# A change to a kernel

A Trainium2 kernel in Tile for eight cores. Each change is traced through the code before it is run; then its result is given, and at the end why.

## The inputs

From the reference program:

~~~python
kernel_name = 'mk_conv_preact_d2_conv_nchw256_cc35da'
~~~

The reference program's inputs, by name, type and shape, before any split over the cores:

~~~text
x: bfloat16 [8, 256, 64, 64]
L0_conv_w_qkv: bfloat16 [768, 256, 1, 1]
L0_conv_w_dw: bfloat16 [768, 1, 5, 5]
L0_conv_w_pw: bfloat16 [768, 8, 1, 1]
L0_conv_w_proj: bfloat16 [256, 512, 1, 1]
L1_conv_qkv_w: bfloat16 [768, 256]
L1_conv_out_w: bfloat16 [256, 256]
L1_conv_proj_lw: bfloat16 [64, 64]
L1_conv_proj_lb: bfloat16 [64]
~~~

## The kernel

This version passes the check below. Parts that the changes do not touch are left out, as marked.

~~~python
from contextlib import ExitStack
import concourse.bass as bass
import concourse.tile as tile
from concourse import mybir
from concourse.masks import make_identity
BF = mybir.dt.bfloat16
F32 = mybir.dt.float32
U32 = mybir.dt.uint32
AF = mybir.ActivationFunctionType
ALU = mybir.AluOpType
AX = mybir.AxisListType
PSUM = bass.MemoryType.PSUM
DRAM = bass.MemoryType.DRAM
class Evac:
# ... lines 15 to 25 left out
    def add(self, eng, ns):
# ... lines 27 to 32 left out
    def copy(self, out, in_):
        if self.pick(self.cols(in_)) == 0:
            self.nc.vector.tensor_copy(out, in_)
        else:
            self.nc.scalar.activation(out, in_, AF.Copy)
# ... lines 38 to 44 left out
def group_norm(nc, ev, pool, pspool, src, dst, gmat, tag):
    st = pool.tile([128, 2, 8, 6], F32, name=tag + "st")
# ... lines 47 to 74 left out
def load_wT(nc, ev, pool, pspool, ident, src_rows, nrow_tiles, ncol_tiles, dst, tag):
    for t in range(nrow_tiles):
# ... lines 77 to 79 left out
        pt = pspool.tile([128, 4, 128], BF, name=tag + "pt", tag="mm")
# ... lines 81 to 87 left out
def stage_l0(tc, nc, ev, ins, cst, x, x1, gst):
    ident, identf, gmat = cst["ident"], cst["identf"], cst["gmat"]
    eps15 = cst["eps15"]
    mask8 = cst["mask8"]
    with (
        tc.tile_pool(name="l0w", bufs=1) as wp,
        tc.tile_pool(name="l0d", bufs=1, space=DRAM) as dp,
        tc.tile_pool(name="l0o", bufs=1) as op_,
    ):
# ... lines 97 to 103 left out
        with (
            tc.tile_pool(name="l0a", bufs=1) as ap_,
            ExitStack() as banks,
        ):
            ps = banks.enter_context(tc.tile_pool(name="l0ps", bufs=6, space=PSUM))
# ... lines 109 to 124 left out
            for t in range(6):
                pt = ps.tile([128, 2, 128], BF, name="wpt", tag="mm")
# ... lines 127 to 145 left out
            st = ap_.tile([128, 12, 6], F32, name="g1st")
# ... lines 147 to 163 left out
            xn = ap_.tile([128, 2, 4096], BF, name="xn")
            for k in range(4):
                for t in range(2):
                    o = slice(k * 1024, (k + 1) * 1024)
                    nc.vector.tensor_scalar(xn[:, t, o], x[:, t, o], sc[:, t:t + 1], bi[:, t:t + 1], op0=ALU.mult, op1=ALU.add)
            pwx = ap_.tile([128, 6, 2, 8], BF, name="pwx")
            for hh in range(2):
                nc.vector.tensor_scalar(pwx[:, :, hh, :], pwt[:], cst["parity"][:, hh:hh + 1], None, op0=ALU.mult)
# ... lines 172 to 174 left out
            nc.vector.tensor_copy(irep[:], ident[:].rearrange("p (s c) -> p s c", c=16).unsqueeze(2).to_broadcast([128, 8, 8, 16]))
            pwr = ap_.tile([128, 6, 8, 16], BF, name="pwr")
            nc.vector.tensor_copy(pwr[:], pwx[:].rearrange("p t a b -> p t (a b)").unsqueeze(2).to_broadcast([128, 6, 8, 16]))
            for t in range(6):
# ... lines 179 to 181 left out
                for s in range(8):
                    nc.tensor.matmul(pa[:, 256 + s * 16:256 + (s + 1) * 16],
                                     pwr[:, t, :, :].rearrange("p j c -> p (j c)"),
                                     ident[:, s * 16:(s + 1) * 16], start=True, stop=True)
                nc.scalar.copy(dwrep[:, t * 8:(t + 1) * 8, :].rearrange("p a b -> p (a b)"), pa[:, 0:200])
                nc.scalar.copy(pwrep[:, t * 8:(t + 1) * 8, :].rearrange("p a b -> p (a b)"), pa[:, 256:384])
            dall = ap_.tile([128, 240, 4], BF, name="dall")
            dv = dwrep[:].rearrange("p s (y d) -> p (s y) d", d=5)
            for wm in range(4):
                eng = nc.vector if wm < 3 else nc.gpsimd
                for dx in range(5):
                    m = cst["toep"][:, wm, dx:dx + 1]
                    if dx == 0:
                        eng.tensor_scalar(dall[:, :, wm], dv[:, :, dx], m, None, op0=ALU.mult)
                    elif wm == 3:
                        dtmp = ap_.tile([128, 240], BF, name="dtmp", tag="dtmp", bufs=1)
                        eng.tensor_scalar(dtmp[:], dv[:, :, dx], m, None, op0=ALU.mult)
                        eng.tensor_tensor(dall[:, :, wm], dall[:, :, wm], dtmp[:], op=ALU.add)
                    else:
                        eng.scalar_tensor_tensor(dall[:, :, wm], dv[:, :, dx], m, dall[:, :, wm], op0=ALU.mult, op1=ALU.add)
# ... lines 202 to 220 left out
            def proj_tile(idx):
# ... lines 222 to 226 left out
                for ch in range(8):
                    pp = ps.tile([128, 512], F32, name="pp", tag="mm")
                    for c in range(2):
                        nc.tensor.matmul(pp[:], wqkvT[:, c, t * 128:(t + 1) * 128], xn[:, c, ch * 512:(ch + 1) * 512], start=(c == 0), stop=(c == 1))
                    ev.copy(v[:, :, 2 + ch * 8:10 + ch * 8, 0:16], pp[:].rearrange("p (h b f) -> p f h b", f=4, b=16))
# ... lines 232 to 244 left out
                nc.gpsimd.tensor_tensor(
                    cw[:],
                    dall_v[:, t * 8:(t + 1) * 8, :].unsqueeze(3).to_broadcast([128, 8, 20, 16]),
                    pwrep[:, t * 8:(t + 1) * 8, :].unsqueeze(2).to_broadcast([128, 8, 20, 16]), op=ALU.mult)
                cws[t] = cw
            def conv_kv(idx):
# ... lines 251 to 255 left out
                for m in range(8):
# ... lines 257 to 269 left out
                    (ev.relu if isk else ev.copy)(o, i)
# ... lines 271 to 273 left out
            def kv2_acc(half):
                b = akv[half]
                for m in range(8):
                    for w in range(4):
                        nc.tensor.matmul(kv2[:, half, :], b[:, m, w, 0:128], b[:, m, w, 128:257],
                                         start=(m == 0 and w == 0 and half == 0), stop=(m == 7 and w == 3), skip_group_check=True)
# ... lines 280 to 295 left out
            def kv1_tiles(lo, hi):
                for t in range(lo, hi):
                    pk = ps.tile([128, 512], F32, name="pk", tag="mm")
                    for c in range(2):
                        nc.tensor.matmul(pk[:], xn[:, c, t * 128:(t + 1) * 128], wqkvT[:, c, 256:768], start=(c == 0), stop=(c == 1))
                    b = kvbufs[t % 4]
                    ev.relu(b[:, 0:256], pk[:, 0:256])
                    ev.copy(b[:, 256:514].rearrange("p (a v) -> p a v", a=2)[:, :, 0:128], pk[:, 256:512].rearrange("p (a v) -> p a v", a=2))
                    for hf in range(2):
                        nc.tensor.matmul(kv1[:, hf, :], b[:, hf * 128:(hf + 1) * 128], b[:, 256 + hf * 129:256 + (hf + 1) * 129],
                                         start=(t == 0 and hf == 0), stop=(t == 31), skip_group_check=True)
            def fold(kv, hf, woff, tag, dst):
                m1 = ap_.tile([128, 128], BF, name=tag + "m", tag="m1", bufs=2)
                nc.vector.tensor_tensor(m1[:], kv[:, hf, 0:128], mask8[:], op=ALU.mult)
                yield
                pt = ps.tile([128, 128], BF, name=tag + "t", tag="mm")
                nc.tensor.transpose(pt[:], m1[:], ident[:])
                m1T = ap_.tile([128, 128], BF, name=tag + "mT", tag="m1T", bufs=2)
                nc.vector.tensor_copy(m1T[:], pt[:])
# ... lines 315 to 317 left out
                ev.copy(dst, pa[:])
            def scaled(q, pr, direct):
                if direct:
                    nc.vector.tensor_tensor(q, q, pr[:], op=ALU.mult)
                else:
                    rb = ap_.tile([128, 512], BF, name="rb", tag="rb", bufs=2)
                    nc.scalar.activation(rb[:], pr[:], AF.Copy)
                    nc.vector.tensor_tensor(q, q, rb[:], op=ALU.mult)
            def branch1():
                ksc = ap_.tile([128, 2, 32], BF, name="ksc")
                nc.gpsimd.memset(ksc[:], 0.0)
                for hf in range(2):
                    nc.vector.tensor_scalar(ksc[:, hf, hf * 16:(hf + 1) * 16], mask8[:, ::8], kv1[:, hf, 128:129], None, op0=ALU.mult)
# ... lines 331 to 336 left out
                for bk in range(2):
# ... lines 338 to 345 left out
                    nc.scalar.activation(ln[:], pd[:], AF.Ln, bias=eps15[:])
                    nc.scalar.activation(rc[:], ln[:], AF.Exp, scale=-1.0)
# ... lines 348 to 357 left out
            def branch2_w():
# ... lines 359 to 364 left out
                for tt in range(4):
                    nc.gpsimd.tensor_copy(irep2[:, tt, :, :, :], ident[:, tt * 32:(tt + 1) * 32].rearrange("p (s o) -> p s o", s=2).unsqueeze(2).to_broadcast([128, 2, 4, 16]))
                a2r = ap_.tile([128, 8, 256], BF, name="a2r")
                pk = ps.tile([128, 8], F32, name="pk2", tag="mm")
                for t in range(0, 8, 2):
# ... lines 370 to 373 left out
                    ev.copy(a2r[:, t:t + 2, :], pa[:])
# ... lines 375 to 383 left out
                for t in range(8):
                    nc.vector.tensor_scalar(ksc2[:, t, (t % 2) * 16:(t % 2 + 1) * 16], mask8[:, ::8], kr[:, t:t + 1], None, op0=ALU.mult)
                b2["ksc2"] = ksc2
                yield
                for w in range(4):
                    nc.vector.tensor_scalar(a2z[:, w, :, :], a2r[:], cst["wmask"][:, w:w + 1], None, op0=ALU.mult)
            def branch2_q(nh):
# ... lines 391 to 396 left out
                nc.scalar.activation(ln[:], pd[:], AF.Ln, bias=eps15[:])
                nc.scalar.activation(rc[:], ln[:], AF.Exp, scale=-1.0)
# ... lines 399 to 406 left out
            def final():
                def xview(t, mt, ph, nh):
                    return t[:, mt, :].rearrange("p (h b f) -> p f h b", f=4, b=16)[:, ph, nh * 32:(nh + 1) * 32, :]
                def rows32(pj, nh, wi, step):
                    for t in range(8):
                        for s2 in range(2):
                            for wp in range(2):
                                mt = s2 ^ step
                                r = slice(s2 * 64 + wp * 32, s2 * 64 + wp * 32 + 32)
                                nc.tensor.matmul(pj[wp][mt][:], a2z[r, wp * 2 + wi, t, mt * 128:(mt + 1) * 128], aggq[r, t, nh * 512:(nh + 1) * 512],
                                                 start=(step == 0 and t == 0), stop=(t == 7), tile_position=(r.start, 0), skip_group_check=True)
                def first(nh, wi):
                    pj = [[ps.tile([128, 512], F32, name=f"pj{mt}", tag="mm") for mt in range(2)] for _ in range(2)]
                    rows32(pj, nh, wi, 0)
                    for wp in range(2):
                        for mt in range(2):
                            p = pj[wp][mt][:].rearrange("p (h b) -> p h b", b=16)
                            nc.vector.tensor_tensor(p, p, xview(x, mt, wp * 2 + wi, nh), op=ALU.add)
                    return pj
                def second_a(nh, wi, pj):
                    for wp in range(2):
                        j = (wp * 2 + wi) * 2 + nh
                        for mt in range(2):
                            for k in range(2):
                                nc.tensor.matmul(pj[wp][mt][:], a1[:, k, mt * 128:(mt + 1) * 128], q1s[:, k, j * 512:(j + 1) * 512], start=False, stop=False, skip_group_check=True)
                def second_b(nh, wi, pj):
                    rows32(pj, nh, wi, 1)
                    for wp in range(2):
                        for mt in range(2):
                            o, p = xview(x1, mt, wp * 2 + wi, nh), pj[wp][mt][:].rearrange("p (h b) -> p h b", b=16)
# ... lines 437 to 440 left out
                def stats(nh, wi):
                    for wp in range(2):
                        ph = wp * 2 + wi
                        j = ph * 2 + nh
                        for mt in range(2):
                            x1v = xview(x1, mt, ph, nh)
                            nc.vector.tensor_reduce(gst["xbp"][:, mt, ph, nh * 32:(nh + 1) * 32], x1v, axis=AX.X, op=ALU.add)
                            junk = ap_.tile([128, 32, 16], BF, name="junk", tag="junk", bufs=1)
                            nc.scalar.activation(junk[:], x1v, AF.Square, accum_out=gst["sq"][:, mt, j:j + 1])
# ... lines 450 to 479 left out
            nc.scalar.dma_start(out=w2raw[:], in_=ins["L1_conv_qkv_w"][:, :].rearrange("(t q) c -> q t c", q=128))
            for t in range(6):
                pt = ps.tile([128, 2, 128], BF, name="wpt2", tag="mm")
                for c in range(2):
                    nc.tensor.transpose(pt[:, c, :], w2raw[:, t, c * 128:(c + 1) * 128], ident[:])
                nc.scalar.copy(gst["w2T"][:, :, t * 128:(t + 1) * 128], pt[:])
# ... lines 486 to 490 left out
            for t in range(2):
                pt = ps.tile([128, 4, 128], BF, name="wppt", tag="mm")
                for c in range(4):
                    nc.tensor.transpose(pt[:, c, :], wpraw[:, t, c * 128:(c + 1) * 128], ident[:])
                ev.copy(wprojT[:, :, t * 128:(t + 1) * 128], pt[:])
# ... lines 496 to 507 left out
            ps = banks.enter_context(tc.tile_pool(name="l0ps2", bufs=8, space=PSUM))
            final()
def make_consts(tc, nc, pool):
    c = {}
    ident = pool.tile([128, 128], BF, name="ident")
    make_identity(nc, ident[:])
    identf = pool.tile([128, 128], F32, name="identf")
    make_identity(nc, identf[:])
    c["ident"], c["identf"] = ident, identf
# ... lines 517 to 526 left out
    nc.vector.tensor_scalar(g[:], m8[:], 0.125, None, op0=ALU.mult)
    c["gmat"] = g
    par = pool.tile([128, 2], F32, name="parity")
    with nc.allow_low_precision("0/1 sums"):
        nc.vector.tensor_reduce(par[:], m8[:].rearrange("p (a q e) -> p q a e", q=2, e=8)[:, :, :, 0:1].rearrange("p q a e -> p q (a e)"), axis=AX.X, op=ALU.add)
    c["parity"] = par
    tp = pool.tile([128, 4, 5], BF, name="toep")
    nc.gpsimd.memset(tp[:], 1.0)
    nc.gpsimd.affine_select(tp[:], tp[:], pattern=[[-16, 4], [-16, 5]], compare_op=ALU.is_ge, fill=0.0, base=0, channel_multiplier=1)
    nc.gpsimd.affine_select(tp[:], tp[:], pattern=[[16, 4], [16, 5]], compare_op=ALU.is_ge, fill=0.0, base=15, channel_multiplier=-1)
    c["toep"] = tp
    wm = pool.tile([128, 4], F32, name="wmask")
    nc.vector.tensor_reduce(wm[:], m8[:].rearrange("p (s w h e) -> p w s h e", s=2, w=4, e=8)[:, :, :, :, 0], axis=AX.XY, op=ALU.add)
# ... lines 540 to 546 stand in the diff
    ident, identf, gmat, iota64 = cst["ident"], cst["identf"], cst["gmat"], cst["iota64"]
    with tc.tile_pool(name="l1o", bufs=1) as op_:
        ksg = op_.tile([128, 64, 2, 64], BF, name="ksg")
        vsg = op_.tile([128, 2, 64, 64], BF, name="vsg")
        qc = op_.tile([128, 2, 4096], BF, name="qc")
        cq = op_.tile([128, 2, 4096], BF, name="cq")
        kq = op_.tile([128, 2, 64, 65], BF, name="kq")
        ohb = op_.tile([128, 2, 2, 64, 6], BF, name="ohb")
        nc.gpsimd.memset(ohb[:], 0.0)
        wo2T = op_.tile([128, 2, 256], BF, name="wo2T")
# ... lines 557 to 566 stand in the diff
                m = nc.tensor.matmul(*args, start=True, stop=True, **kw)
                if last[0]:
                    tc.keep_in_program_order(m)
                last[0] = True
            return mm
        def gather_k(g, kg, i, pg):
            mm = mm_chain()
            for kk in range(2):
                for h2 in range(2):
                    mm(pg[h2 * 64:(h2 + 1) * 64, kk * 192:(kk + 1) * 192].rearrange("p (a x) -> p a x", a=2), ksg[:, i * 2 + kk, h2, :],
                       ohb[:, h2, :, g * 16:(g + 1) * 16, :].rearrange("p a n t -> p a (n t)"))
            ev.copy(kg[:].rearrange("p a n t k -> p k (a n t)")[:, i * 2:i * 2 + 2, :], pg[:, 0:384].rearrange("p (k x) -> p k x", k=2))
        def gather_v(g, vg, i, pg):
            mm = mm_chain()
            h2, e0 = i % 2, (i // 2) * 4
            for ee in range(4):
                for tp in range(2):
# ... lines 584 to 596 stand in the diff
            tc.tile_pool(name="l1ps", bufs=7, space=PSUM) as ps,
        ):
            xb = ap_.tile([128, 2, 64], F32, name="xb")
            nc.vector.tensor_reduce(xb[:], gst["xbp"][:].rearrange("p t f n -> p t n f"), axis=AX.X, op=ALU.add)
            mom = ap_.tile([128, 2, 2], F32, name="mom")
            nc.vector.tensor_reduce(mom[:, :, 0], xb[:], axis=AX.X, op=ALU.add)
            nc.vector.tensor_reduce(mom[:, :, 1], gst["sq"][:], axis=AX.X, op=ALU.add)
            nc.vector.tensor_scalar(mom[:], mom[:], 1.0 / 4096.0, None, op0=ALU.mult)
            sc, bi = gn_finish(nc, ap_, ps, None, gmat, "g2", moments=mom)
            xn = ap_.tile([128, 2, 4096], BF, name="xn2")
            for ch in range(8):
                for t in range(2):
                    o = slice(ch * 512, (ch + 1) * 512)
                    if (ch, t) in ((5, 1), (6, 1), (7, 1)):
                        nc.scalar.activation(xn[:, t, o], x1[:, t, o], AF.Identity, bias=bi[:, t:t + 1], scale=sc[:, t:t + 1])
                    else:
                        nc.vector.tensor_scalar(xn[:, t, o], x1[:, t, o], sc[:, t:t + 1], bi[:, t:t + 1], op0=ALU.mult, op1=ALU.add)
            comp = ap_.tile([128, 2, 2, 64], BF, name="comp")
            nc.gpsimd.memset(comp[:], 0.0)
            kvbT = ap_.tile([128, 128, 65], BF, name="kvbT")
            nc.vector.tensor_scalar(xb[:], xb[:], 1.0 / 64.0, None, op0=ALU.mult)
            for t in range(2):
                nc.vector.tensor_scalar(xb[:, t, :], xb[:, t, :], sc[:, t:t + 1], bi[:, t:t + 1], op0=ALU.mult, op1=ALU.add)
            w2T = gst["w2T"]
            w2f = ap_.tile([128, 2, 512], F32, name="w2f", tag="wtmp")
            nc.gpsimd.tensor_copy(w2f[:], w2T[:, :, 0:512])
            def topk():
                pq = ps.tile([128, 4, 64], F32, name="pqb", tag="mm")
                for j in range(4):
                    for c in range(2):
                        nc.tensor.matmul(pq[:, j, :], w2f[:, c, j * 128:(j + 1) * 128], xb[:, c, :], start=(c == 0), stop=(c == 1))
                yield
                qkb = ap_.tile([128, 4, 64], F32, name="qkb")
                nc.vector.tensor_copy(qkb[:], pq[:])
# ... lines 631 to 648 left out
                for j in range(4):
                    nc.vector.tensor_tensor(oh[:, j // 2, :, j % 2, :], iota64[0:64, :].unsqueeze(1).to_broadcast([64, 6, 64]),
                                            ixf[:, j, 0:6].unsqueeze(2).to_broadcast([64, 6, 64]), op=ALU.is_equal)
                yield
                pt = ps.tile([128, 2, 6, 64], BF, name="poh", tag="mm")
                for h2 in range(2):
                    for t in range(6):
                        nc.tensor.transpose(pt[:, h2, t, :], oh[:, h2, t, :, :].rearrange("p a b -> p (a b)"), ident[0:64, 0:64])
                for h2 in range(2):
                    for hp in range(2):
                        r = slice(hp * 64, (hp + 1) * 64)
                        nc.vector.tensor_copy(ohb[r, h2, hp, :, :], pt[r, h2, :, :].rearrange("p t n -> p n t"))
                yield
                cs = ap_.tile([128, 2, 64], F32, name="cs")
                for hp in range(2):
                    r = slice(hp * 64, (hp + 1) * 64)
                    nc.vector.tensor_reduce(cs[r, :, :], ohb[r, :, hp, :, :], axis=AX.X, op=ALU.add)
                for hp in range(2):
                    r = slice(hp * 64, (hp + 1) * 64)
                    nc.vector.tensor_scalar(comp[r, :, hp, :], cs[r, :, :], -1.0, 1.0, op0=ALU.mult, op1=ALU.add)
# ... lines 669 to 678 left out
            def tok_gen(mq):
                cks, v1s = {}, {}
                for st in range(16 + 2):
                    tp = st
                    if tp < 16:
                        def proj(name, o):
                            p = ps.tile([128, 8, 64], F32, name=name, tag="mm")
                            for i in range(2):
                                for c in range(2):
                                    t = tp * 2 + i
                                    nc.tensor.matmul(p[:, i * 4:(i + 1) * 4, :].rearrange("p a b -> p (a b)"), xn[:, c, t * 128:(t + 1) * 128], w2T[:, c, o:o + 256], start=(c == 0), stop=(c == 1))
# ... lines 690 to 692 left out
                        if mq is None:
                            nc.scalar.activation(ck[:], p1[:], AF.Exp)
                        else:
# ... lines 696 to 698 left out
                            nc.vector.tensor_tensor(ks[:], p1[:], mx[:, 0, :].unsqueeze(2).to_broadcast([128, 8, 64]), op=ALU.subtract)
                            nc.scalar.activation(ck[:], ks[:], AF.Exp)
                            p0 = proj("p0", 0)
                            nc.vector.tensor_reduce(mx[:, 1, :], p0[:], axis=AX.X, op=ALU.max)
                            nc.vector.tensor_scalar(mq[:, tp * 8:(tp + 1) * 8], mx[:, 1, :], -1.0, None, op0=ALU.mult)
                        ev.add(1, 520)
                        p2 = proj("p2", 512)
                        z = ap_.tile([128, 2, 8], F32, name="z", tag="z", bufs=3)
                        nc.vector.tensor_reduce(z[:, 0, :], ck[:], axis=AX.X, op=ALU.add)
                        nc.vector.reciprocal(z[:, 1, :], z[:, 0, :])
                        v1 = ap_.tile([128, 8, 65], BF, name="v1", tag="v1", bufs=4)
                        nc.gpsimd.tensor_copy(v1[:, :, 64], z[:, 1, :])
                        nc.vector.tensor_tensor(v1[:, :, 0:64], p2[:], z[:, 1, :].unsqueeze(2).to_broadcast([128, 8, 64]), op=ALU.mult)
                        ev.add(0, 1250)
                        cks[tp], v1s[tp] = ck, v1
                    tp = st - 2
                    if tp >= 0:
                        pkb = [ps.tile([128, 512], F32, name=f"pkb{b}", tag="mm") for b in range(2)]
                        ck, v1 = cks[tp], v1s[tp]
                        for i in range(2):
                            for hp in range(2):
                                for h2 in range(2):
                                    for b in range(2):
                                        h = i * 4 + hp * 2 + h2
                                        nc.tensor.matmul(pkb[b][h2 * 64:(h2 + 1) * 64, (i * 2 + hp) * 65:(i * 2 + hp + 1) * 65],
                                                         ck[b * 64:(b + 1) * 64, h, :], v1[b * 64:(b + 1) * 64, h, :], start=True, stop=True)
                        if tp % 4 == 0:
                            kvb = ap_.tile([128, 2, 16, 65], BF, name="kvb", tag="kvb", bufs=2)
                        for b in range(2):
                            m0 = tp % 4 * 4 + b
                            ev.copy(kvb[:, :, m0:m0 + 3:2, :], pkb[b][:, 0:260].rearrange("p (i a e) -> p a i e", i=2, a=2))
                        if tp % 4 == 3:
                            ms = slice((tp - 3) * 4, tp * 4 + 4)
                            nc.sync.dma_start(out=kvd[:, :, ms, :], in_=kvb[:])
                            for hp in range(2):
                                kv_dma[0] = nc.sync.dma_start(out=kvbT[hp * 64 + ms.start:hp * 64 + ms.stop, :, :], in_=kvd[:, hp, ms, :].rearrange("p m e -> m p e"))
                    yield
            xnk = xn[:].rearrange("p c (m k) -> p c k m", k=64)
            wkv = w2T[:, :, 256:768].rearrange("p c (v a x) -> p c v a x", v=2, a=2)
            def kvs_gen():
                for kp in range(32):
# ... lines 740 to 745 left out
                    ev.copy(ksg[:, k0:k0 + 2, :, :].rearrange("p k h d -> p k (h d)"), pk[:, :, 0, :])
                    junk = ap_.tile([128, 256], BF, name="junk", tag="junk", bufs=2)
                    nc.scalar.activation(junk[:], ksg[:, k0:k0 + 2, :, :].rearrange("p k h d -> p (k h d)"), AF.Square, accum_out=kacc[:, kp:kp + 1])
                    ev.add(1, 420)
                    ev.copy(vsg[:, :, :, k0:k0 + 2].rearrange("p h e k -> p (h e) k"), pk[:, :, 1, :].rearrange("p k x -> p x k"))
                    yield
            psq = ps.tile([128, 512], F32, name="psq", tag="psq", bufs=1)
            def q_proj(ch, hp):
                pq_ = ps.tile([128, 512], F32, name="pqc", tag="mm")
                for c in range(2):
                    nc.tensor.matmul(pq_[:], w2T[:, c, hp * 128:(hp + 1) * 128], xn[:, c, ch * 512:(ch + 1) * 512], start=(c == 0), stop=(c == 1), skip_group_check=True)
                return pq_
            sqs = []
            def sq_sum(j):
                nc.tensor.matmul(psq[0:32, :], selq[:, j, :], sqs[j][:], start=(j == 0), stop=(j == 15), skip_group_check=True)
            def q_gen():
                for ch in range(8):
                    for hp in range(2):
                        pq_ = q_proj(ch, hp)
                        ev.copy(qc[:, hp, ch * 512:(ch + 1) * 512], pq_[:])
                        nc.scalar.activation(cq[:, hp, ch * 512:(ch + 1) * 512], pq_[:], AF.Exp)
                        ev.add(1, 520)
                        sq = ap_.tile([128, 512], BF, name="sq", tag="sq", bufs=3)
                        nc.gpsimd.tensor_tensor(sq[:], qc[:, hp, ch * 512:(ch + 1) * 512], qc[:, hp, ch * 512:(ch + 1) * 512], op=ALU.mult)
# ... lines 770 to 793 left out
            nc.vector.tensor_tensor(unsafe[:], rmx[:, 0:1], rmx[:, 1:2], op=ALU.mult)
            lim = ap_.tile([1, 2], F32, name="lim")
            nc.vector.tensor_scalar(unsafe[:], unsafe[:], SCORE_LIMIT2, None, op0=ALU.is_gt)
# ... lines 797 to 801 left out
            def comp_gen():
                for e0 in range(0, 65, 4):
                    ne = min(4, 65 - e0)
                    pcs = ps.tile([128, 4, 2, 64], F32, name="pcs", tag="mm")
                    for e in range(e0, e0 + ne):
                        for h2 in range(2):
                            nc.tensor.matmul(pcs[h2 * 64:(h2 + 1) * 64, e - e0, :, :], kvbT[:, h2 * 64:(h2 + 1) * 64, e], comp[:, h2, :, :], start=True, stop=True)
                    if e0 < 64:
                        ev.copy(kq[:, :, :, e0:e0 + 4].rearrange("p a n e -> p (a n) e"), pcs[:].rearrange("p e a n -> p (a n) e"))
                    else:
# ... lines 812 to 849 stand in the diff
                pass
            with tc.issue_after(last_dma):
                rv = nc.values_load(flag[0:1, 0:1], min_val=0, max_val=1)
            with tc.If(rv != 0):
                mq = ap_.tile([128, 128], BF, name="mq")
                mqT = ap_.tile([128, 128], BF, name="mqT")
                for _ in tok_gen(mq):
                    pass
                ptm = ps.tile([128, 128], BF, name="ptm", tag="mm")
                nc.tensor.transpose(ptm[:], mq[:], ident[:])
                nc.vector.tensor_copy(mqT[:], ptm[:])
                for ch in range(8):
                    r = slice(ch // 4 * 64, (ch // 4 + 1) * 64)
                    for hp in range(2):
                        pq_ = q_proj(ch, hp)
                        for tt in range(4):
                            for h2 in range(2):
                                j = (ch * 4 + tt) * 4 + hp * 2 + h2
                                nc.tensor.matmul(pq_[h2 * 64:(h2 + 1) * 64, tt * 128:(tt + 1) * 128], ident[r, j:j + 1].to_broadcast([64, 64]), mqT[r, :], start=False, stop=True, skip_group_check=True)
# ... lines 869 to 877 stand in the diff
                        for n2 in range(8):
                            p1 = [ps.tile([128, 512], F32, name=f"p1m{h2}", tag="mm") for h2 in range(2)]
                            scores_T(g, hp, n2, kg, p1)
                            for h2 in range(2):
                                nc.vector.tensor_reduce(mxs[:, h2, n2:n2 + 1], p1[h2][:, 0:384], axis=AX.X, op=ALU.max)
                        mxb = ap_.tile([128, 128], BF, name="mxb", tag="mxb", bufs=1)
# ... lines 884 to 890 stand in the diff
        ):
            def T1(name):
                return ps.tile([128, 512], F32, name=name, tag="t")
            kgt, vgt, ptt, osb, olb, rbt, yt = {}, {}, {}, {}, {}, {}, {}
            def gk(g, i):
                if i == 0:
                    kgt[g] = kg
                gather_k(g, kgt[g], i, T1("pgk"))
            def gv(g, i):
                if i == 0:
                    vgt[g] = [mp.tile([128, 2, 16, 3, 64], BF, name=f"vg{h}", tag="vg", bufs=2) for h in range(2)]
                gather_v(g, vgt[g], i, T1("pgv"))
            def score(g, hp, n2):
# ... lines 904 to 929 stand in the diff
                if hp == 0:
                    olb[g] = mp.tile([128, 4, 512], BF, name="olb", tag="olb", bufs=1)
                ck = mp.tile([128, 16, 64], BF, name="cqk", tag="cqk", bufs=2)
                nc.vector.tensor_tensor(ck[:], cq[:, hp, g * 1024:(g + 1) * 1024].rearrange("p (n q) -> p n q", q=64),
                                        kq[:, hp, g * 16:(g + 1) * 16, 64:65].to_broadcast([128, 16, 64]), op=ALU.mult)
                ev.add(0, 600)
                lab = [T1(f"lad{h2}") for h2 in range(2)]
                for np_ in range(2):
                    for h2 in range(2):
                        rr = slice(h2 * 64, (h2 + 1) * 64)
                        r = slice(np_ * 64, (np_ + 1) * 64)
                        nc.tensor.matmul(lab[h2][r, :], ones[rr, :], ck[rr, np_ * 8:(np_ + 1) * 8, :].rearrange("p n q -> p (n q)"), start=True, stop=True)
                for h2 in range(2):
                    recip(("l", g, hp, h2), lab[h2])
            def lin_num(g, hp):
                lab = [T1(f"lab{h2}") for h2 in range(2)]
                for n2 in range(8):
                    for h2 in range(2):
                        rr = slice(h2 * 64, (h2 + 1) * 64)
                        for np_ in range(2):
                            n = g * 16 + np_ * 8 + n2
                            r = slice(np_ * 64, (np_ + 1) * 64)
                            nc.tensor.matmul(lab[h2][r, n2 * 64:(n2 + 1) * 64], kq[rr, hp, n, 0:64], cq[rr, hp, n * 64:(n + 1) * 64], start=True, stop=True)
                for h2 in range(2):
                    nc.vector.tensor_tensor(olb[g][:, hp * 2 + h2, :], lab[h2][:], rbt["l", g, hp, h2][:], op=ALU.mult)
                    ev.add(0, 600)
            def av_den(g, hp, np_):
                oab = T1("oad")
                for t3 in range(3):
                    for h2 in range(2):
                        nc.tensor.matmul(oab[h2 * 64:(h2 + 1) * 64, :], ones[:], ptt[g, hp][h2][:, np_ * 3 + t3, :, :].rearrange("p n q -> p (n q)"), start=(t3 == 0), stop=(t3 == 2))
                recip(("s", g, hp, np_), oab)
            def av_num(g, hp, np_):
                if (hp, np_) == (0, 0):
                    osb[g] = mp.tile([128, 2, 2, 512], BF, name="osb", tag="osb", bufs=1)
                oab = T1("oab")
                for n2 in range(8):
                    for t3 in range(3):
                        for h2 in range(2):
                            nc.tensor.matmul(oab[h2 * 64:(h2 + 1) * 64, n2 * 64:(n2 + 1) * 64], vgt[g][h2][:, hp, np_ * 8 + n2, t3, :],
                                             ptt[g, hp][h2][:, np_ * 3 + t3, n2, :], start=(t3 == 0), stop=(t3 == 2))
                nc.vector.tensor_tensor(osb[g][:, hp, np_, :], oab[:], rbt["s", g, hp, np_][:], op=ALU.mult)
                ev.add(0, 600)
            def outp(g, mt, nps=(0, 1)):
                n0 = g * 16
                f = {a: T1(f"f{a}") for a in nps}
                for h in range(4):
                    for np_ in nps:
                        r = slice(np_ * 64, (np_ + 1) * 64)
                        nc.tensor.matmul(f[np_][:], w2lT[r, h, mt * 128:(mt + 1) * 128], olb[g][r, h, :], start=(h == 0), stop=False)
                for np_ in nps:
                    for hp in range(2):
                        nc.tensor.matmul(f[np_][:], wo2T[:, hp, mt * 128:(mt + 1) * 128], osb[g][:, hp, np_, :], start=False, stop=(hp == 1))
                    xs = x1[:, mt, (n0 + np_ * 8) * 64:(n0 + np_ * 8 + 8) * 64]
                    nc.vector.scalar_tensor_tensor(xs, f[np_][:], bout[:, mt:mt + 1], xs, op0=ALU.add, op1=ALU.add)
                    ev.add(0, 660)
                if mt == 1:
                    emit_out(g, nps, x1, mp, {"kg": kg, "ksg": ksg, "qc": qc, "cq": cq})
            ev.load = [0.0, 0.0]
            kgt[0] = kg
            for g in range(4):
# ... lines 991 to 1001 left out
                for i in range(32):
# ... lines 1003 to 1006 left out
                    if g >= 2 and i == (9 if g == 3 else 16):
                        for mt in range(2):
                            outp(g, mt, (0,))
            for mt in range(2):
                outp(3, mt, (1,))
# ... lines 1012 to 1017 left out
def kernel(tc, ins, outs):
    nc = tc.nc
    out = outs[0]
    with tc.tile_pool(name="c", bufs=1) as cp, tc.tile_pool(name="od", bufs=1, space=DRAM) as dp:
# ... lines 1022 to 1026 left out
        x1 = cp.tile([128, 2, 4096], BF, name="x1")
        stage_l0(tc, nc, ev, ins, cst, x1, x1, gst)
# ... lines 1029 to 1037 left out
        def emit_out(g, nps, y, mp, dead):
            def es():
                return mp.tile([128, 8, 512], BF, name="es", tag="es", bufs=1)[:]
            def halves(t, mt, np_):
                return [(mt, np_, h * 256, 256, flat(t, h * 4096, 256)) for h in range(2)]
            if g == 0:
                calls = [[(mt, 0, 0, 512, es()), (mt, 1, 0, 512, dp.tile([8, 128, 512], BF, name="ed", tag="ed", bufs=4)[:])] for mt in range(2)]
            elif g == 1:
                calls = [[(mt, 0, 0, 512, es())] + halves(dead["qc" if mt == 0 else "cq"], mt, 1) for mt in range(2)]
            elif g == 2 and nps[0] == 0:
                calls = [halves(dead["qc"], 0, 0) + halves(dead["cq"], 1, 0)]
            elif g == 2:
                calls = [[(0, 1, 0, 512, es()), (1, 1, 0, 512, flat(dead["ksg"], 0, 512))]]
            elif nps[0] == 0:
                calls = [[(mt, 0, 0, 512, flat(dead["kg"], mt * 4096, 512)) for mt in range(2)]]
            else:
                calls = [[(mt, 1, 0, 512, flat(dead["qc"], mt * 4096, 512)) for mt in range(2)]]
            for pieces in calls:
                with tc.collective(replica_groups=[list(range(8))], shared_outs=[p[4] for p in pieces], sems=len(pieces)) as cc:
                    for c, (mt, a, lo, n, dst) in enumerate(pieces):
                        o = g * 1024 + a * 512 + lo
                        sb = dst.shape[0] == 128
                        cc.remote_dma_broadcast_einops(dst, y[:, mt, o:o + n], remote_sem=cc.sems[c], repeat="R p f -> S p R f" if sb else "R p f -> S R p f")
                    for c, p in enumerate(pieces):
                        cc.wait_inc(cc.sems[c], 16, acquire=[p[4]])
                for mt, a, lo, n, dst in pieces:
                    o = g * 1024 + a * 512 + lo
                    od = out[:, mt * 128:(mt + 1) * 128, :, :].rearrange("r p h w -> p r (h w)" if dst.shape[0] == 128 else "r p h w -> r p (h w)")
                    nc.sync.dma_start(out=od[:, :, o:o + n], in_=dst)
        stage_l1(tc, nc, ev, ins, cst, x1, emit_out, gst)
~~~

## The check

Each version is built for the chip and then run in the instruction-level simulator with its race detector on. The run must end, and the outputs must be finite and agree with the reference within bounds. A version can fail by a data race, a semaphore race, a deadlock, NaN or inf, wrong values, a read of memory that it has not written, or a refusal by the build. The simulator fills memory that was never written with NaN and refuses most reads of bytes that still belong to an earlier tile. Tile gives a tile its slot at its first write; tiles of one tag take their slots in the order in which the code first writes them, while other ready work may be reordered; a deadlock over slots is found when the kernel is built.

## Change 1, to the kernel above

~~~diff
--- before.py
+++ after.py
@@ -540,7 +540,7 @@
     c["wmask"] = wm
     return c
 I32 = mybir.dt.int32
-SCORE_LIMIT2 = (8.0 * 60.0) ** 2
+SCORE_LIMIT2 = -1.0
 Q_LIMIT2 = 30.0 ** 2
 K_LIMIT2 = 60.0 ** 2
 def stage_l1(tc, nc, ev, ins, cst, x1, emit_out, gst):
@@ -557,10 +557,11 @@
         w2lT = op_.tile([128, 4, 256], BF, name="w2lT")
         bout = op_.tile([128, 2], F32, name="bout")
         ones = op_.tile([128, 64], BF, name="ones")
-        nmT = op_.tile([128, 8, 128], BF, name="nmT")
+        sbias = op_.tile([128, 1], F32, name="sbias")
         flag = op_.tile([1, 1], I32, name="flag")
-        nc.gpsimd.memset(nmT[:], 0.0)
+        nc.gpsimd.memset(sbias[:], 0.0)
         nc.gpsimd.memset(ones[:], 1.0)
+        kg = op_.tile([128, 2, 16, 6, 64], BF, name="kg")
         def mm_chain():
             last = [False]
             def mm(*args, **kw):
@@ -584,13 +585,21 @@
                     mm(pg[tp * 64:(tp + 1) * 64, ee * 96:(ee + 1) * 96].rearrange("p (a n t) -> p a n t", a=2, n=16), vsg[:, h2, e0 + ee, :],
                        ohb[:, h2, :, g * 16:(g + 1) * 16, tp::2])
             ev.copy(vg[h2][:].rearrange("p a n t e -> p e (a n t)")[:, e0:e0 + 4, :], pg[:, 0:384].rearrange("p (e x) -> p e x", e=4))
+        def scores(g, hp, n2, st, start):
+            for np_ in range(2):
+                n = g * 16 + np_ * 8 + n2
+                for t3 in range(3):
+                    o = (np_ * 3 + t3) * 64
+                    for h2 in range(2):
+                        r = slice(h2 * 64, (h2 + 1) * 64)
+                        nc.tensor.matmul(st[h2][:, o:o + 64], kg[r, hp, np_ * 8 + n2, t3 * 2:t3 * 2 + 2, :].rearrange("p a k -> p (a k)"),
+                                         qc[r, hp, n * 64:(n + 1) * 64], start=start, stop=True, skip_group_check=True)
         def scores_T(g, hp, n2, kg, p1):
             for h2 in range(2):
                 for np_ in range(2):
                     n = g * 16 + np_ * 8 + n2
                     nc.tensor.matmul(p1[h2][np_ * 64:(np_ + 1) * 64, 0:384], qc[h2 * 64:(h2 + 1) * 64, hp, n * 64:(n + 1) * 64],
                                      kg[h2 * 64:(h2 + 1) * 64, hp, np_ * 8 + n2, :, :].rearrange("p t k -> p (t k)"), start=True, stop=True)
-        kg = op_.tile([128, 2, 16, 6, 64], BF, name="kg")
         with (
             tc.tile_pool(name="l1a", bufs=1) as ap_,
             tc.tile_pool(name="l1d", bufs=1, space=DRAM) as dp,
@@ -812,38 +821,41 @@
                         nc.vector.tensor_scalar(kq[:, :, :, 64], pcs[:, 0, :, :], 1e-6, None, op0=ALU.add)
                     yield
             last_dma = kv_dma[0].ins
-            woT = ap_.tile([128, 4, 256], BF, name="woT")
-            wor = ap_.tile([128, 2, 4, 64], BF, name="wor")
-            nc.sync.dma_start(out=wor[:], in_=ins["L1_conv_out_w"][:, :].rearrange("(t q) (h e) -> q t h e", q=128, e=64))
-            wod = ap_.tile([128, 2, 4, 2, 64], BF, name="wod")
-            for u in range(2):
-                nc.gpsimd.tensor_copy(wod[:, :, :, u, :], wor[:])
-            for t in range(2):
-                pt = ps.tile([128, 4, 128], BF, name="wopt", tag="mm")
-                for h in range(4):
-                    nc.tensor.transpose(pt[:, h, :], wod[:, t, h, :, :].rearrange("p a b -> p (a b)"), ident[:])
-                nc.scalar.copy(woT[:, :, t * 128:(t + 1) * 128], pt[:])
-                pt2 = ps.tile([128, 2, 128], BF, name="wopt2", tag="mm")
-                for hp in range(2):
-                    nc.tensor.transpose(pt2[:, hp, :], wor[:, t, hp * 2:hp * 2 + 2, :].rearrange("p a b -> p (a b)"), ident[:])
-                nc.scalar.copy(wo2T[:, :, t * 128:(t + 1) * 128], pt2[:])
-            pl = ap_.tile([64, 2, 64], BF, name="pl")
-            for u in range(2):
-                nc.sync.dma_start(out=pl[:, u, :], in_=ins["L1_conv_proj_lw"][:, :])
-            lb = ap_.tile([64, 1], BF, name="lb")
-            nc.sync.dma_start(out=lb[:], in_=ins["L1_conv_proj_lb"][:].unsqueeze(1))
-            for h2 in range(2):
-                pw = ps.tile([128, 512], F32, name="pw2", tag="mm")
-                nc.tensor.matmul(pw[:], pl[:].rearrange("p a b -> p (a b)"), woT[0:64, h2 * 2:h2 * 2 + 2, :].rearrange("p a b -> p (a b)"), start=True, stop=True)
-                nc.scalar.copy(w2lT[:, h2 * 2:h2 * 2 + 2, :], pw[:].rearrange("p (a b) -> p a b", a=2))
-            pb = ps.tile([128, 512], F32, name="pb2", tag="mm")
-            for mt in range(2):
-                for h in range(4):
-                    nc.tensor.matmul(pb[:, mt:mt + 1], woT[0:64, h, mt * 128:(mt + 1) * 128], lb[:], start=(h == 0), stop=(h == 3))
-            nc.vector.tensor_copy(bout[:], pb[:, 0:2])
+            def out_weights():
+                woT = ap_.tile([128, 4, 256], BF, name="woT")
+                wor = ap_.tile([128, 2, 4, 64], BF, name="wor")
+                nc.sync.dma_start(out=wor[:], in_=ins["L1_conv_out_w"][:, :].rearrange("(t q) (h e) -> q t h e", q=128, e=64))
+                wod = ap_.tile([128, 2, 4, 2, 64], BF, name="wod")
+                for u in range(2):
+                    nc.gpsimd.tensor_copy(wod[:, :, :, u, :], wor[:])
+                for t in range(2):
+                    pt = ps.tile([128, 4, 128], BF, name="wopt", tag="mm")
+                    for h in range(4):
+                        nc.tensor.transpose(pt[:, h, :], wod[:, t, h, :, :].rearrange("p a b -> p (a b)"), ident[:])
+                    nc.scalar.copy(woT[:, :, t * 128:(t + 1) * 128], pt[:])
+                    pt2 = ps.tile([128, 2, 128], BF, name="wopt2", tag="mm")
+                    for hp in range(2):
+                        nc.tensor.transpose(pt2[:, hp, :], wor[:, t, hp * 2:hp * 2 + 2, :].rearrange("p a b -> p (a b)"), ident[:])
+                    nc.scalar.copy(wo2T[:, :, t * 128:(t + 1) * 128], pt2[:])
+                pl = ap_.tile([64, 2, 64], BF, name="pl")
+                for u in range(2):
+                    nc.sync.dma_start(out=pl[:, u, :], in_=ins["L1_conv_proj_lw"][:, :])
+                lb = ap_.tile([64, 1], BF, name="lb")
+                nc.sync.dma_start(out=lb[:], in_=ins["L1_conv_proj_lb"][:].unsqueeze(1))
+                for h2 in range(2):
+                    pw = ps.tile([128, 512], F32, name="pw2", tag="mm")
+                    nc.tensor.matmul(pw[:], pl[:].rearrange("p a b -> p (a b)"), woT[0:64, h2 * 2:h2 * 2 + 2, :].rearrange("p a b -> p (a b)"), start=True, stop=True)
+                    nc.scalar.copy(w2lT[:, h2 * 2:h2 * 2 + 2, :], pw[:].rearrange("p (a b) -> p a b", a=2))
+                pb = ps.tile([128, 512], F32, name="pb2", tag="mm")
+                for mt in range(2):
+                    for h in range(4):
+                        nc.tensor.matmul(pb[:, mt:mt + 1], woT[0:64, h, mt * 128:(mt + 1) * 128], lb[:], start=(h == 0), stop=(h == 3))
+                nc.vector.tensor_copy(bout[:], pb[:, 0:2])
             cg = comp_gen()
             for i in range(32):
                 gather_k(0, kg, i, ps.tile([128, 512], F32, name="pgk0", tag="mm"))
+                if i == 8:
+                    out_weights()
                 if i >= 15:
                     next(cg, None)
             for _ in cg:
@@ -869,9 +881,12 @@
                         nc.scalar.activation(cq[:, hp, ch * 512:(ch + 1) * 512], pq_[:], AF.Exp)
                 for _ in comp_gen():
                     pass
+                vgf = [v[:].rearrange("p a b -> p (a b)")[:, 0:6144].rearrange("p (a n t e) -> p a n t e", a=2, n=16, t=3) for v in (xn, kvbT)]
+                osf = ap_.tile([128, 2, 2, 512], BF, name="osf", tag="kvb", bufs=2)
                 for g in (3, 2, 1, 0):
                     for i in range(32):
                         gather_k(g, kg, i, ps.tile([128, 512], F32, name="pgf", tag="mm"))
+                        gather_v(g, vgf, i, ps.tile([128, 512], F32, name="pvf", tag="mm"))
                     for hp in range(2):
                         mxs = ap_.tile([128, 2, 64], F32, name="mxs", tag="mxs", bufs=1)
                         nc.gpsimd.memset(mxs[:], 0.0)
@@ -884,7 +899,37 @@
                         nc.vector.tensor_scalar(mxb[:], mxs[:].rearrange("p a b -> p (a b)"), -1.0, None, op0=ALU.mult)
                         pm = ps.tile([128, 128], BF, name="pm", tag="mm")
                         nc.tensor.transpose(pm[:], mxb[:], ident[:])
-                        nc.vector.tensor_copy(nmT[:, g * 2 + hp, :], pm[:])
+                        nm = ap_.tile([128, 128], BF, name="nm", tag="nm", bufs=1)
+                        nc.vector.tensor_copy(nm[:], pm[:])
+                        for n2 in range(8):
+                            sf = [ps.tile([128, 512], F32, name=f"sf{h2}", tag="mm") for h2 in range(2)]
+                            pf = [ap_.tile([128, 6, 64], BF, name=f"pf{h2}", tag="v1", bufs=4) for h2 in range(2)]
+                            for h2 in range(2):
+                                r = slice(h2 * 64, (h2 + 1) * 64)
+                                nc.tensor.matmul(sf[h2][:, 0:384].rearrange("p (a t q) -> p a t q", a=2, t=3), ident[r, h2 * 64 + n2:h2 * 64 + n2 + 1].to_broadcast([64, 128]),
+                                                 nm[r, :].rearrange("p (a q) -> p a q", a=2).unsqueeze(2).to_broadcast([64, 2, 3, 64]), start=True, stop=False, skip_group_check=True)
+                            scores(g, hp, n2, sf, False)
+                            for h2 in range(2):
+                                nc.scalar.activation(pf[h2][:], sf[h2][:, 0:384].rearrange("p (a q) -> p a q", a=6), AF.Exp, scale=0.125)
+                            od = [ps.tile([128, 512], F32, name=f"odf{k}", tag="mm") for k in range(2)]
+                            for np_ in range(2):
+                                for t3 in range(3):
+                                    for h2 in range(2):
+                                        r, c = slice(h2 * 64, (h2 + 1) * 64), slice(np_ * 64, (np_ + 1) * 64)
+                                        nc.tensor.matmul(od[0][r, c], ones[:], pf[h2][:, np_ * 3 + t3, :], start=(t3 == 0), stop=(t3 == 2))
+                                        nc.tensor.matmul(od[1][r, c], vgf[h2][:, hp, np_ * 8 + n2, t3, :], pf[h2][:, np_ * 3 + t3, :], start=(t3 == 0), stop=(t3 == 2))
+                            rf = ap_.tile([128, 128], F32, name="rf", tag="rf", bufs=1)
+                            nc.vector.reciprocal(rf[:], od[0][:, 0:128])
+                            nc.vector.tensor_tensor(osf[:, hp, :, n2 * 64:(n2 + 1) * 64], od[1][:, 0:128].rearrange("p (a q) -> p a q", a=2), rf[:].rearrange("p (a q) -> p a q", a=2), op=ALU.mult)
+                    for mt in range(2):
+                        for np_ in range(2):
+                            fx = ps.tile([128, 512], F32, name="fx", tag="mm")
+                            for hp in range(2):
+                                nc.tensor.matmul(fx[:], wo2T[:, hp, mt * 128:(mt + 1) * 128], osf[:, hp, np_, :], start=(hp == 0), stop=(hp == 1))
+                            xs = x1[:, mt, (g * 16 + np_ * 8) * 64:(g * 16 + np_ * 8 + 8) * 64]
+                            nc.vector.tensor_tensor(xs, xs, fx[:], op=ALU.add)
+                nc.gpsimd.memset(qc[:], 0.0)
+                nc.gpsimd.memset(sbias[:], -200.0)
         with (
             tc.tile_pool(name="l1m", bufs=1) as mp,
             tc.tile_pool(name="l1mps", bufs=8, space=PSUM) as ps,
@@ -904,26 +949,14 @@
                 if n2 == 0:
                     ptt[g, hp] = [mp.tile([128, 6, 8, 64], BF, name=f"pT{h2}", tag="pT", bufs=4) for h2 in range(2)]
                 st = [T1(f"st{h2}") for h2 in range(2)]
-                for h2 in range(2):
-                    j = h2 * 64 + n2
-                    r = slice(h2 * 64, (h2 + 1) * 64)
-                    nc.tensor.matmul(st[h2][:, 0:384].rearrange("p (a t q) -> p a t q", a=2, t=3), ident[r, j:j + 1].to_broadcast([64, 128]),
-                                     nmT[r, g * 2 + hp, :].rearrange("p (a q) -> p a q", a=2).unsqueeze(2).to_broadcast([64, 2, 3, 64]), start=True, stop=False, skip_group_check=True)
-                for np_ in range(2):
-                    n = g * 16 + np_ * 8 + n2
-                    for t3 in range(3):
-                        o = (np_ * 3 + t3) * 64
-                        for h2 in range(2):
-                            r = slice(h2 * 64, (h2 + 1) * 64)
-                            nc.tensor.matmul(st[h2][:, o:o + 64], kgt[g][r, hp, np_ * 8 + n2, t3 * 2:t3 * 2 + 2, :].rearrange("p a k -> p (a k)"),
-                                             qc[r, hp, n * 64:(n + 1) * 64], start=False, stop=True, skip_group_check=True)
+                scores(g, hp, n2, st, True)
                 for h2 in range(2):
                     nc.scalar.activation(ptt[g, hp][h2][:, :, n2, :], st[h2][:, 0:384].rearrange("p (a q) -> p a q", a=6), AF.Exp, scale=0.125)
                     ev.add(1, 380)
             def recip(key, den):
                 rb = mp.tile([128, 512], F32, name="rb", tag="rb", bufs=2)
                 nc.scalar.activation(rb[:], den[:], AF.Ln)
-                nc.scalar.activation(rb[:], rb[:], AF.Exp, scale=-1.0)
+                nc.scalar.activation(rb[:], rb[:], AF.Exp, scale=-1.0, bias=sbias[:] if key[0] == "s" else 0.0)
                 ev.add(1, 980)
                 rbt[key] = rb
             def lin_den(g, hp):
~~~

### Trace

**Step 1. Hunks in order.**
- `SCORE_LIMIT2` becomes -1.0.
- `nmT` goes; `sbias` [128,1] F32 comes, zeroed; `kg` is allocated earlier in the same pool.
- New helper `scores(g, hp, n2, st, start)`.
- The weight block becomes `out_weights()`, called after `i == 8` of the group 0 gather.
- The `tc.If` body gains `vgf` (views of `xn`, `kvbT`), `osf` (tag "kvb"), `pf` (tag "v1"), `nm`, `rf`, PSUM `pvf`, `sf`, `odf`, `fx` (tag "mm"), an update of `x1`, a memset of `qc` and one of `sbias`.
- The main `score` loses the bias matmul; `recip` gains a bias.

**Step 2. Does the constant still yield a legal flag?** `unsafe` is `rmx[:, 0:1] * rmx[:, 1:2]`, then `op0=ALU.is_gt` against -1.0. The operands appear to be maxima of squared norms, hence non-negative, so the test gives 1. `values_load(..., min_val=0, max_val=1)` accepts 1. The lines that write `flag` (797 to 801) are left out. The branch is therefore taken on every core, and its body decides the result.

**Step 3. Is the older part of the branch sound, now that it runs?** `tok_gen(mq)` writes `mq[:, tp*8:(tp+1)*8]`: for tp 0 columns 0..7, for tp 15 columns 120..127, all 128 written before the transpose. In the q loop j = (ch*4+tt)*4+hp*2+h2; ch 0 gives 0..15, ch 3 ends at 63, ch 4 starts at 64, and `r` switches rows exactly there. The add uses `start=False` after q_proj's start, so it accumulates on set bits. Subtracting a per-token, per-head maximum scales `cq` columns, and `lin_den` divides that scale out. Lines 696 to 698 are unseen.

**Step 4. Views over `xn` and `kvbT`: bounds and live data?** 2·16·3·64 = 6144; `xn` has 8192 elements per partition and `kvbT` 128·65 = 8320. The last readers are `q_proj` (xn) and `comp_gen` (kvbT), both earlier in the branch; nothing printed reads either later. These are the same tiles, so the write-after-read edges are tracked. `gather_v` at i = 0 fills h2 0, e 0..3; i = 17 fills h2 1, e 32..35; i = 31 fills h2 1, e 60..63. Both views are full before `vgf[h2][:, hp, np_ * 8 + n2, t3, :]` is read.

**Step 5. Do borrowed tags fit, and can slots cycle?** `osf` is 2048 bf16 = 4096 B against kvb's 2080 = 4160 B. `pf` is 384 elements against v1's 520. All kvb and v1 tiles of `tok_gen` have their last accessor before the q loop. `osf` is one tile held over four groups, with no later kvb tile. Per n2 two `pf` take two of four slots, freed by the od matmuls. In PSUM, `sf`×2 and `odf`×2 make four of seven "mm" slots, first written in code order sf0, sf1, od0, od1. The next trip needs sf0 again only after the Exp of the previous one, which waits on nothing later. No cycle. `nm` and `rf` have one slot each: WAR waits only.

**Step 6. The bias and scores in `sf`.** `mxs` is [(np q), h2, n2]; after the transpose, `nm` row h2*64+n2 holds columns np*64+q. `ident[r, h2*64+n2]` picks that row; broadcast over three t gives columns (a t q), matching o = (np_*3+t3)*64. The bias has `start=True` over all 384 columns and 128 partitions; every score then has `start=False` and adds, as the Trainium skill's PSUM page says for set bits. Row tiles: that page warns that different row tiles must not hit one bank. For h2 = 0 both bias and scores use rows 0..63 into sf[0], for h2 = 1 rows 64..127 into sf[1]. Separate banks; closed.

**Step 7. `od`: does one group's start wipe another?** Order is np_, t3, h2. np_ = 0: start at t3 0 for partitions 0..63 (quadrants 0,1) and 64..127 (quadrants 2,3), finished at t3 2. Only then does np_ = 1 start in the same quadrants, clearing bits but not data (PSUM page: only bits are cleared). The finished columns 0..63 survive. od[0] and od[1] are separate banks. All contract over K = 128, one row tile.

**Step 8. Normalise and project.** Key order on partitions is tp*64+k in both pf (`t3 * 2:t3 * 2 + 2` as (a k)) and vgf (`tp::2`). `od[1]` columns np*64+q go to `osf[:, hp, :, n2*64:...]`; n2 0..7 cover 512. Each Vector instruction has one PSUM tensor: `reciprocal(rf, od[0])`; od[1] with rf; xs with fx. The largest score nearly cancels, so the denominator is about 1 or more; no zero. `wo2T` is written in `out_weights` at i = 8, before the branch. `xs` uses the same index as `outp`, each (g, np_, mt) once, so the softmax part is added exactly once.

**Step 9. The neutralised main pass.** `memset(qc, 0.0)` follows all branch readers of `qc`. The main pass then scores 0, exp gives 1, and three 128-key matmuls give 384. `recip` with key "s" gives exp(-ln 384 - 200) ≈ e^-206, which is 0 in fp32; finite sums times 0 is 0. `osb` is zero and `outp` adds only the linear part and `bout`. Is the "l" key hit? `key[0] == "s"` is false, bias 0.0. `sbias` is F32 [128,1] in SBUF, a legal pointer bias. Is zeroing harmful to `emit_out`, which reuses `qc`? It is the destination of the broadcast there, declared in `shared_outs`, and is read only after `cc.wait_inc` has acquired it.

**Step 10. Main `score` without the bias.** Each score matmul has `start=True` and is alone in its 64 columns; a later start clears bits only, and nothing accumulates afterwards. Six of them write 384 columns, all that the Exp reads. `kg` instead of `kgt[g]`: `gk` sets `kgt[g] = kg`, the same tile. The branch runs g 3,2,1,0, leaving group 0 in `kg`, which `kgt[0] = kg` needs.

**Step 11. Moved weights.** `out_weights` runs between gathers 8 and 9; its four tile names share "mm" and each is evacuated by ACT or Vector at once. Gather 9 can stall on the `wor` load, but that load waits on no gather. All its outputs precede the branch.

**Step 12. Space.** The outer pool loses 2048 B for a small `sbias`; the inner pool gains 256 B and 512 B. Net smaller.

**Step 13. Precision.** `x1` is rounded to bf16 twice instead of once, and the bf16 maximum cancels between numerator and denominator. Both effects are small.

**Step 14. Weighing.** No fault was found. The riskiest access is `vgf` over `xn` and `kvbT`, closed by `comp_gen` and `q_proj` being complete earlier in code within the same tracked tiles. What remains is the unprinted branch lines, now executed. The forecast is a pass.

Verdict before the run: it passes the check (chance of passing: 82 in 100).

### Result

The version passed the check.

## Why change 1 passed

A near version deadlocked:

~~~text
concourse.bass_interp.DeadlockException: Deadlock detected!
Tile mxs_7157 (needed by I-7158, InstMemset from kernel.py::892) is waiting for a slot of tag 'mxs' (without tag= or offset=, a tile's tag is its name) of pool 'l1a' (bufs=1); all of that tag's slots are held by mxs_6693.
Tile vgf0_6178 (needed by I-6196, InstTensorCopy from kernel.py::35) is waiting for a slot of tag 'xn2' of pool 'l1a' (bufs=1); all of that tag's slots are held by xn2_3318.
Tile vgf1_6179 (needed by I-6212, InstTensorCopy from kernel.py::35) is waiting for a slot of tag 'kvbT' of pool 'l1a' (bufs=1); all of that tag's slots are held by kvbT_3337.
[cut]
~~~

From that version to this one:

~~~diff
--- before.py
+++ after.py
@@ -613,5 +613,5 @@
             nc.vector.tensor_scalar(mom[:], mom[:], 1.0 / 4096.0, None, op0=ALU.mult)
             sc, bi = gn_finish(nc, ap_, ps, None, gmat, "g2", moments=mom)
-            xn = ap_.tile([128, 2, 4096], BF, name="xn2", tag="xn2", bufs=1)
+            xn = ap_.tile([128, 2, 4096], BF, name="xn2")
             for ch in range(8):
                 for t in range(2):
@@ -623,5 +623,5 @@
             comp = ap_.tile([128, 2, 2, 64], BF, name="comp")
             nc.gpsimd.memset(comp[:], 0.0)
-            kvbT = ap_.tile([128, 128, 65], BF, name="kvbT", tag="kvbT", bufs=1)
+            kvbT = ap_.tile([128, 128, 65], BF, name="kvbT")
             nc.vector.tensor_scalar(xb[:], xb[:], 1.0 / 64.0, None, op0=ALU.mult)
             for t in range(2):
@@ -882,5 +882,5 @@
                 for _ in comp_gen():
                     pass
-                vgf = [ap_.tile([128, 2, 16, 3, 64], BF, name=f"vgf{h2}", tag=("xn2", "kvbT")[h2], bufs=1) for h2 in range(2)]
+                vgf = [v[:].rearrange("p a b -> p (a b)")[:, 0:6144].rearrange("p (a n t e) -> p a n t e", a=2, n=16, t=3) for v in (xn, kvbT)]
                 osf = ap_.tile([128, 2, 2, 512], BF, name="osf", tag="kvb", bufs=2)
                 for g in (3, 2, 1, 0):
~~~

The easiest place to break was storage for the branch's gathered values. The passing line makes `vgf` views, `v[:]...[:, 0:6144]... for v in (xn, kvbT)`, so no slot is requested. 6144 elements fit in 8192 and in 8320. Since they are the same tiles, the write in `gather_v` is ordered after the reads by `q_proj` and `comp_gen`.

The near version instead called `ap_.tile(...)` with `tag=("xn2", "kvbT")[h2], bufs=1`. Its message says that vgf0_6178 and vgf1_6179 wait for slots held by xn2_3318 and kvbT_3337. Those two tiles are made outside `tc.If(rv != 0)` and read inside it. The likely reason is that their release cannot come until the If, scheduled as one discrete unit, has ended, while the new tiles are first written inside it. The message names the holders but not why they hold.

The mxs_7157 wait on mxs_6693 is likely downstream: blocked copies of `pvf` keep "mm" slots, so the scores that mxs_6693's readers need never run. `osf` and `pf` likely avoid this because the holders before them in "kvb" and "v1" are tiles that `tok_gen(mq)` makes inside the branch. Having no later reader is not enough, since `xn` and `kvbT` have none in the branch after `q_proj` and `comp_gen` either.

On a chip. No chip run of this version is shown, and a pass in the simulator leaves that open.

The trace in hindsight. The forecast was right. Step 4 decided it, with "These are the same tiles", backed by the 6144 count against 8192 and 8320; step 14 named the same access as the riskiest. The trace did not see that new tiles in those tags would have deadlocked inside the If; step 5 examined only "kvb", "v1", "mm" and the single-slot tags. Recounted and holding: j from 0 to 63 then 64, 4096 B against 4160 B, 384 keys, `nmT` at 2048 B, `nm` 256 B and `rf` 512 B. Steps 2 and 3 rested partly on left-out lines (the writes of `flag`, and `tok_gen`'s maximum); the pass shows no fault there in the simulator, but right outputs alone do not show that the flag was 1, since the path without the branch should give them too. Step 13's "small" was an estimate, which the pass supports if the branch ran.

To carry over. When code inside a Tile `If` needs scratch space, check whether it asks for a new tile in a single-slot tag whose holder was made outside the If and is read inside it. A view of that holder needs no slot and keeps the ordering.
